# A change to a kernel

A Trainium2 kernel in raw Bass. Each change is traced through the code before it is run; then its result is given, and at the end why.

## The inputs

From the reference program:

~~~python
kernel_name = 'mk_recurrent_d4_jaxref_r8_752bb3'
~~~

The reference program's inputs, by name, type and shape:

~~~text
L0_attn_query: float32 [4, 1024, 128]
L0_attn_in_proj_w: float32 [384, 128]
L0_attn_out_proj_w: float32 [128, 128]
L0_ffn_W_r: float32 [128, 128]
L0_ffn_W_k: float32 [128, 128]
L0_ffn_W_v: float32 [128, 128]
L0_ffn_mu_r: float32 [128]
L0_ffn_mu_k: float32 [128]
L1_attn_Wq: float32 [128, 128]
L1_attn_bq: float32 [128]
L1_attn_Wk: float32 [128, 128]
L1_attn_bk: float32 [128]
L1_attn_Wv: float32 [128, 128]
L1_attn_bv: float32 [128]
L1_attn_Wo: float32 [128, 128]
L1_attn_bo: float32 [128]
L1_ffn_Wg: float32 [128, 8]
L1_ffn_bg: float32 [8]
L1_ffn_W1: float32 [8, 128, 256]
L1_ffn_b1: float32 [8, 256]
L1_ffn_W2: float32 [8, 256, 128]
L1_ffn_b2: float32 [8, 128]
L2_attn_Wq: float32 [128, 128]
L2_attn_bq: float32 [128]
L2_attn_Wk: float32 [128, 128]
L2_attn_bk: float32 [128]
L2_attn_Wv: float32 [128, 128]
L2_attn_bv: float32 [128]
L2_attn_Wo: float32 [128, 128]
L2_attn_bo: float32 [128]
L2_attn_W1: float32 [128, 512]
L2_attn_b1: float32 [512]
L2_attn_W2: float32 [512, 128]
L2_attn_b2: float32 [128]
L2_attn_g1: float32 [128]
L2_attn_beta1: float32 [128]
L2_attn_g2: float32 [128]
L2_attn_beta2: float32 [128]
L2_ffn_gate_w: float32 [128, 8]
L2_ffn_gate_b: float32 [8]
L2_ffn_w1: float32 [8, 128, 512]
L2_ffn_b1: float32 [8, 512]
L2_ffn_w2: float32 [8, 512, 128]
L2_ffn_b2: float32 [8, 128]
L3_attn_ln_w: float32 [128]
L3_attn_ln_b: float32 [128]
L3_attn_in_proj_w: float32 [644, 128]
L3_attn_conv_w: float32 [384, 4]
L3_attn_conv_b: float32 [384]
L3_attn_dt_bias: float32 [4]
L3_attn_A_log: float32 [4]
L3_attn_Dvec: float32 [4]
L3_attn_rms_w: float32 [256]
L3_attn_out_proj_w: float32 [128, 256]
L3_ffn_wqkv: float32 [2, 128, 1536]
L3_ffn_q_scale: float32 [2, 64]
L3_ffn_k_scale: float32 [2, 64]
L3_ffn_wo: float32 [2, 512, 128]
L3_ffn_ln_g: float32 [2, 128]
L3_ffn_ln_b: float32 [2, 128]
L3_ffn_w1: float32 [2, 128, 682]
L3_ffn_b1: float32 [2, 682]
L3_ffn_w2: float32 [2, 341, 128]
L3_ffn_b2: float32 [2, 128]
~~~

## The kernel

This version passes the check below. Parts that the changes do not touch are left out, as marked.

~~~python
from contextlib import ExitStack, contextmanager
import numpy as np
import concourse.bass as bass
from concourse import mybir
F32 = mybir.dt.float32
BF16 = mybir.dt.bfloat16
U32 = mybir.dt.uint32
ALU = mybir.AluOpType
ACT = mybir.ActivationFunctionType
AX = mybir.AxisListType
B, T, C = 4, 1024, 128
P = 128
NT = T // P
HALF = 512
NH, DH = 16, 8
GH = 4
# ... lines 17 to 110 left out
def constants():
# ... lines 112 to 123 left out
    parts += [("local_qk", np.where((k2 > q) | (q - k2 > 64), -BIG, 0.0)),
              ("shift", (k == q + 1) * 1.0), ("carry", ((q == P - 1) & (k == 0)) * 1.0), ("tri", (q <= k) * 1.0), ("ones", np.ones((P, P))),
# ... lines 126 to 137 left out
class Net:
# ... lines 139 to 145 left out
    def phase(self, kind, names):
        self.n += 1
        sems, mem = ExitStack(), ExitStack()
        S = {n: sems.enter_context(self.nc.semaphore(f"{kind}_{n}_{self.n}")) for n in names}
        self.stale, before = self.stale_next, self.sems_before
# ... lines 151 to 154 left out
        if before is not None:
# ... lines 156 to 162 left out
    def psum(self, name, shape, dt=F32):
        return self.mem.enter_context(self.nc.psum_tensor(f"{name}_{self.n}", shape, dt))
# ... lines 165 to 167 left out
def weave(*streams):
    heads = [[next(s, None), s] for s in streams]
    while True:
        left = [h for h in heads if h[0] is not None]
        if not left:
# ... lines 173 to 178 stand in the diff
        @block.sync
        def _(sp):
            for dst, src in net.loads:
                sp.dma_start(dst, src).then_inc(S["landed"], 16)
            sp.wait_ge(S["landed"], 16 * len(net.loads))
        @block.vector
        def _(dve):
            dve.wait_ge(S["landed"], 16 * len(net.loads))
            for dst, src in net.casts:
                nc.vector.tensor_copy(dst, src).then_inc(S["done"], 1)
            nc.vector.memset(net.count[:, :], 0.0).then_inc(S["done"], 1)
def layer_norm(net, src, dst_tok=None, dst_ch=None, gamma=None, beta=None, load=None, settle=None):
    nc = net.nc
    with net.phase("ln", ["landed", "stat", "var", "std", "rstd", "norm", "turned"]) as (S, blk):
        st = net.tmp("st", [P, NT, 6])
        mv = net.tmp("mv", [P, NT, 2])
        std = net.tmp("std", [P, NT])
# ... lines 196 to 201 stand in the diff
            @block.sync
            def _(sp):
                net.clear_previous(sp)
                if settle is not None:
                    sp.wait_ge(net.early[settle], 16 * PIECES)
                if load is not None:
                    sp.dma_start(src[:, :, :], load).then_inc(S["landed"], 16)
            @block.vector
            def _(dve):
                if load is not None:
# ... lines 212 to 226 left out
            def _(act):
                act.wait_ge(S["var"], NT + 1)
                nc.scalar.activation(std[:, :], std[:, :], ACT.Sqrt).then_inc(S["std"], 1)
                if dst_ch is not None:
                    for i in range(2):
                        act.wait_ge(S["turned"], i + 1)
                        if gamma is None:
                            nc.scalar.activation(dst_ch[:, i * HALF:(i + 1) * HALF], turn[:, i, :], ACT.Identity)
                        else:
                            nc.scalar.activation(dst_ch[:, i * HALF:(i + 1) * HALF], turn[:, i, :], ACT.Identity,
# ... lines 237 to 242 stand in the diff
                        last = nc.tensor.transpose(turn[:, t // 4, t % 4 * P:(t % 4 + 1) * P], out[:, t, :], net.ident)
                        if t % 4 == 3:
                            last.then_inc(S["turned"], 1)
@contextmanager
def attention_memory(net):
    with ExitStack() as keep:
        def kept(name, shape, dt=F32):
            return keep.enter_context(net.nc.sbuf_tensor(f"{name}_{net.n}", shape, dt))
        net.qs = [kept(f"qs{i}", [P, 2, GH, HALF], BF16) for i in range(2)]
        net.ks = [kept(f"ks{i}", [P, GH, T], BF16) for i in range(2)]
        net.prob = kept("prob", [P, PROBS, GH, HALF])
        net.vst = kept("vst", [P, 2, NT, GH, 32])
        net.mhalf = kept("mhalf", [P, 2, GH, 4, 2])
        net.mrow = kept("mrow", [P, 2, GH * 4])
        net.neg = kept("neg", [GH * 4, 2, 3, P], BF16)
        net.nrest = kept("nrest", [GH * 4, P])
        net.osb = kept("osb", [P, 2, HALF])
        net.rec = kept("rec", [P, 4, GH])
        net.small = kept("ffn_small", [P, SMALL])
# ... lines 262 to 264 left out
def load_stack(net, sp, g, landed):
    for r in range(3):
        for i in range(2):
            sp.dma_start(net.qs[g % 2][24 * r:24 * r + 24, i, :, :],
                         net.q_scr[GH * g:GH * g + GH, :, :, i * HALF:(i + 1) * HALF].rearrange("h a d t -> (a d) h t")).then_inc(landed, 16)
        sp.dma_start(net.ks[g % 2][24 * r:24 * r + 24, :, :],
# ... lines 271 to 277 stand in the diff
        self.land = 17.0 if rope else 12.0
        flat = net.prob[:, :, :, :].rearrange("p b h c -> p (b h c)")
        self.part = [net.qs[1][:, :, :, :].rearrange("p i h c -> p (i h c)")[:, 0:3 * T].rearrange("p (a t) -> p a t", a=3),
# ... lines 281 to 285 left out
        self.S, self.pa, self.pb, self.pv = S, pa, pb, pv
    def tensor(self, pe):
        nc, S, w = self.net.nc, self.S, self.w
        for u, (m, c) in enumerate(self.units):
            yield 0.2 + 1.8 * u
            x = self.src_ch[:, c * HALF:(c + 1) * HALF]
            if u >= 2:
                pe.wait_ge(S["value"], u - 1)
# ... lines 294 to 296 left out
            last.then_inc(S["product"], 1)
        for t in range(NT):
# ... lines 299 to 302 left out
            if t % 4 == 3:
                last.then_inc(S["vmm"], 1)
    def vector(self, dve):
        net, nc, S, bias, bias_s = self.net, self.net.nc, self.S, self.bias, self.bias_s
        ta, tb, rest = self.ta, self.tb, self.rest
        for u, (m, c) in enumerate(self.units):
            cs = slice(c * HALF, (c + 1) * HALF)
            yield 2.0 + 1.9 * u
            dve.wait_ge(S["product"], u + 1)
            if self.rope:
                bq = 0.0 if bias is None else bias["qk"[m]]
                bs = 0.0 if bias_s is None else bias_s["qk"[m]]
                if u >= 2:
                    dve.wait_ge(S["sum"], u - 1)
                nc.vector.scalar_tensor_tensor(out=tb[:, u % 2, :], in0=self.pb[u % 2], scalar=bs, in1=net.rope_sin[:, cs],
                                               op0=ALU.add, op1=ALU.mult).then_inc(S["s"], 1)
                nc.vector.scalar_tensor_tensor(out=rest[:, u, :], in0=self.pa[u % 2], scalar=bq, in1=net.rope_cos[:, cs],
                                               op0=ALU.add, op1=ALU.mult).then_inc(S["value"], 1)
                dve.wait_ge(S["s"], u + 1)
                dve.wait_ge(S["value"], u + 1)
                nc.vector.tensor_tensor(ta[:, u, :], rest[:, u, :], tb[:, u % 2, :], ALU.add).then_inc(S["sum"], 1)
            else:
                nc.vector.tensor_scalar(ta[:, u, :], self.pa[u % 2], bias["qk"[m]], None, ALU.add).then_inc(S["value"], 1)
        for i in range(2):
            yield 10.5 + i
            dve.wait_ge(S["vmm"], i + 1)
            dst = net.v_tok[:, 4 * i:4 * i + 4, :]
            src = self.pv[i].rearrange("p (t c) -> p t c", t=4)
            if bias is None:
                nc.vector.tensor_copy(dst, src).then_inc(S["vout"], 1)
            else:
                nc.vector.tensor_tensor(dst, src, bias["v"].unsqueeze(1).broadcast_to([P, 4, C]), ALU.add).then_inc(S["vout"], 1)
    def scalar(self, act):
        nc, S, part = self.net.nc, self.S, self.part
        steps = sorted([(3.5 + 1.9 * u, 0, u) for u in range(4)] + [(6.3 + 1.9 * u, 1, u) for u in range(4)])
        for at, a, u in steps:
# ... lines 339 to 341 left out
            if a == 0:
                act.wait_ge(S["sum" if self.rope else "value"], u + 1)
                nc.scalar.activation(part[m][:, 0, cs], self.ta[:, u, :], ACT.Copy).then_inc(S["p1"], 1)
            else:
                act.wait_ge(S["r1"], u + 1)
                nc.scalar.activation(part[m][:, 1, cs], self.rest[:, u, :], ACT.Copy).then_inc(S["p2"], 1)
    def gpsimd(self, pool):
        net, nc, S, part = self.net, self.net.nc, self.S, self.part
        yield -1.0
        nc.gpsimd.memset(net.ks[0][64:96, :, :].bitcast(U32), 0x3F803F80).then_inc(S["ones"], 1)
        pool.wait_ge(S["ones"], 1)
        steps = sorted([(4.7 + 1.9 * u, 0, u) for u in range(4)] + [(7.4 + 1.9 * u, 1, u) for u in range(4)])
        for at, a, u in steps:
# ... lines 355 to 357 left out
            if a == 0:
                pool.wait_ge(S["p1"], u + 1)
                nc.gpsimd.tensor_tensor(self.rest[:, u, :], self.ta[:, u, :], part[m][:, 0, cs], ALU.subtract).then_inc(S["r1"], 1)
            else:
                pool.wait_ge(S["p2"], u + 1)
                nc.gpsimd.tensor_tensor(part[m][:, 2, cs], self.rest[:, u, :], part[m][:, 1, cs], ALU.subtract).then_inc(S["p3"], 1)
        yield self.land + 6.0
        pool.wait_ge(S["k_others"], 16 * 5)
        pool.wait_ge(S["v_ready"], 2)
        nc.gpsimd.memset(net.ks[1][64:96, :, :].bitcast(U32), 0x3F803F80).then_inc(S["ones1"], 1)
        pool.wait_ge(S["ones1"], 1)
    def transfers(self, sp):
        net, S, part = self.net, self.S, self.part
        ks, qs = net.ks[0], net.qs[0]
        first, others = slice(0, GH * DH), slice(GH * DH, C)
        yield -1.0
        sp.wait_ge(S["p3"], 2)
        for a in range(5):
            sp.dma_start(net.k_scr[0:GH, a], part[1][first, a % 3, :]).then_inc(S["k_first"], 16)
        sp.wait_ge(S["ones"], 1)
# ... lines 378 to 384 stand in the diff
            for a in range(3):
                sp.dma_start(net.q_scr[0:GH, a, :, cs], part[0][first, a, cs]).then_inc(S["q_first"], 16)
            sp.wait_ge(S["q_first"], 48 * (i + 1))
            for r in range(3):
                sp.dma_start(qs[24 * r:24 * r + 24, i, :, :],
                             net.q_scr[0:GH, :, :, cs].rearrange("h a d t -> (a d) h t")).then_inc(S[("first", "second")[i]], 16)
        for a in range(5):
            sp.dma_start(net.k_scr[GH:NH, a], part[1][others, a % 3, :]).then_inc(S["k_others"], 16)
        for a in range(3):
            sp.dma_start(net.q_scr[GH:NH, a], part[0][others, a, :]).then_inc(S["stored"], 16)
        sp.wait_ge(S["stored"], 16 * 3)
        sp.wait_ge(S["ones1"], 1)
        load_stack(net, sp, 1, S["stack1"])
class Clock:
    def __init__(self, marks):
        self.marks = marks
    def at(self, y):
        return y + sum(n for m, n in self.marks if m <= y)
    def inside(self, i, share):
        return self.marks[i][0] + sum(n for _, n in self.marks[:i]) + 0.99 * share * self.marks[i][1]
NEG = 5.0
def attention_layer(net, mode, scale, proj, ffn):
# ... lines 407 to 456 left out
        _, kt, q0, q1 = blocks[b]
# ... lines 458 to 512 left out
    for i, (_, kind, e, _) in enumerate(side):
# ... lines 514 to 517 left out
    with net.phase("att", names + proj.names + ffn.names) as (S, blk):
        net.stale_next = net.stale_next + ffn.used_up
        qs, ks, prob, vst, mhalf, mrow, neg, nrest, osb, rec = (net.qs, net.ks, net.prob, net.vst, net.mhalf, net.mrow, net.neg,
                                                                net.nrest, net.osb, net.rec)
        ps_st = net.psum("ps_st", [P, 3, HALF])
        ps_o = net.psum("ps_o", [P, HALF])
        mx = net.psum("mx", [P, 2, HALF])
        ffn.bank = net.psum("ff", [P, 2, HALF])
        proj.start(S, [ps_st[:, 0, :], ps_st[:, 1, :]], [mx[:, 0, :], mx[:, 1, :]], [ps_st[:, 2, :], ps_o[:, :]])
        ffn.start(S, clock)
        ffn.calm = [clock.at(y) + 0.8 for y in begin[:NB]]
# ... lines 529 to 531 left out
        def transfers(sp):
            yield -2.0
            net.clear_previous(sp)
            for e, (g, hf) in enumerate(batches):
# ... lines 536 to 543 left out
                if hf == 0 and 1 <= g and g + 1 < NG:
                    yield clock.at(begin[e]) + 0.6
                    sp.wait_ge(S["scores"], GH * (closes[e - 1] + 1))
                    load_stack(net, sp, g + 1, stack[(g + 1) % 2])
            sp.wait_ge(S["neg_landed"], 48 * NB)
        def scores(pe):
            def values(b):
# ... lines 551 to 556 left out
                pe.wait_ge(S["exped"], GH * (b + 1))
                for a, z in pieces[b]:
                    for h in range(GH):
# ... lines 560 to 562 left out
            for b, (e, kt, q0, q1) in enumerate(blocks):
                g, hf = batches[e]
                for h in range(GH):
                    u = GH * b + h
# ... lines 567 to 569 left out
                    if u == 0:
                        pe.wait_ge(S["value"], 4)
                        pe.wait_ge(S["vout"], 2)
# ... lines 573 to 575 left out
                    last = nc.tensor.matmul(ps_st[:, u % 3, 0:q1 - q0], ks[g % 2][0:KR, h, kt * P:(kt + 1) * P],
                                            qs[g % 2][0:KR, hf, h, q0 - hf * HALF:q1 - hf * HALF], start=True, stop=not masks)
                    for j, (m, a, z, c0, c1) in enumerate(masks):
                        last = nc.tensor.matmul(ps_st[:, u % 3, c0:c1], net.ident_bf, m[:, a:z], start=False, stop=(j == len(masks) - 1))
                    last.then_inc(S["scores"], 1)
                    if h == 3 and b >= 1:
                        yield values_at(b - 1)
# ... lines 583 to 588 stand in the diff
                yield at
                if i >= 2:
                    pe.wait_ge(S["mx_used"], i - 1)
                elif proj.rope:
                    pe.wait_ge(S["s"], 3 + i)
                bank = mx[:, i % 2, :]
                if kind == "fill":
                    t, k0, k1, h0, heads, _ = fills[e][n]
# ... lines 597 to 603 stand in the diff
                    if e == 1 and n == 0:
                        pe.wait_ge(S["second"], 16 * 3)
                    masks = max_masks(t, k0, k1)
                    for j in range(heads):
                        last = nc.tensor.matmul(bank[:, j * w:(j + 1) * w], qs[g % 2][0:R, hf, h0 + j, (t - 4 * hf) * P:(t - 4 * hf + 1) * P],
                                                ks[g % 2][0:R, h0 + j, k0:k1], start=True, stop=not masks)
                        for k, (m, a, z, c0, c1) in enumerate(masks):
                            last = nc.tensor.matmul(bank[:, j * w + c0:j * w + c1], net.ident_bf, m[:, a:z], start=False,
                                                    stop=(k == len(masks) - 1))
                    last.then_inc(S["mx_full"], 1)
                elif kind == "max":
                    pe.wait_ge(S["combined"], e + 1)
                    nc.tensor.transpose(bank[0:GH * 4, 0:P], mrow[:, hf, :], net.ident).then_inc(S["mx_full"], 1)
# ... lines 617 to 621 left out
        def exponentials(act):
            for b, (e, kt, q0, q1) in enumerate(blocks):
                for h in range(GH):
                    u = GH * b + h
                    yield score_at(b, h)
                    act.wait_ge(S["scores"], u + 1)
                    if u == 0:
                        act.wait_ge(S["p3"], 4)
                    if h == 0 and b >= PROBS:
                        act.wait_ge(S["summed"], b - PROBS + 1)
                    nc.scalar.activation(prob[:, b % PROBS, h, 0:q1 - q0], ps_st[:, u % 3, 0:q1 - q0], ACT.Exp,
# ... lines 633 to 642 left out
        def reductions(dve):
# ... lines 644 to 647 left out
            for i, (at, kind, e, n) in enumerate(side):
# ... lines 649 to 659 left out
                elif kind == "max":
# ... lines 661 to 664 left out
                    m = bank[0:GH * 4, 0:P]
# ... lines 666 to 678 left out
                else:
                    dve.wait_ge(S["mx_full"], i + 1)
                    dve.wait_ge(S["mx_used"], i)
                    o = bank.rearrange("p (t h c) -> p t h c", t=4, h=GH)
# ... lines 683 to 685 left out
                    dst = net.ctx_tok[:, 4 * hf:4 * hf + 4, g * GH * DH:(g + 1) * GH * DH].rearrange("p t (h d) -> p t h d", h=GH)
                    nc.vector.tensor_tensor(dst, o[:, :, :, 0:DH], rec[:, :, :].unsqueeze(3).broadcast_to([P, 4, GH, DH]),
                                            ALU.mult).then_inc(S["mx_used"], 1)
        def stationary_values(pool):
            yield max(proj.land, 14.0)
            pool.wait_ge(S["p3"], 4)
# ... lines 692 to 695 left out
            for g in range(NG):
                yield clock.at(begin[2 * g - 2] + 3.0) if g >= 2 else max(proj.land, 14.0) + 1.0
                if g == 0:
                    pool.wait_ge(S["vout"], 2)
                if g >= 2:
                    pool.wait_ge(S["summed"], closes[2 * g - 3] + 1)
                nc.gpsimd.tensor_copy(vst[:, g % 2, :, :, 0:DH],
                                      net.v_tok[:, :, g * GH * DH:(g + 1) * GH * DH].rearrange(
                                          "p t (h d) -> p t h d", h=GH)).then_inc(S["v_ready"], 1)
        with blk as block:
            @block.sync
            def _(sp):
# ... lines 708 to 714 stand in the diff
            @block.vector
            def _(dve):
                weave(reductions(dve), proj.vector(dve), ffn.vector(dve))
            @block.gpsimd
            def _(pool):
                weave(stationary_values(pool), proj.gpsimd(pool), ffn.gpsimd(pool))
def linear_tok(net, src_tok, w, dst_tok, bias=None, plus=None):
    nc = net.nc
    with net.phase("lin", ["turned", "ch", "product", "added"]) as (S, blk):
        turn = net.psum("turn", [P, 2, HALF])
        out = net.psum("out", [P, 2, HALF])
        ch = net.tmp("ch", [P, T])
        with blk as block:
            @block.sync
            def _(sp):
                net.clear_previous(sp)
            @block.tensor
            def _(pe):
                for i in range(2):
                    for j in range(4):
                        last = nc.tensor.transpose(turn[:, i, j * P:(j + 1) * P], src_tok[:, 4 * i + j, :], net.ident)
                    last.then_inc(S["turned"], 1)
                for i in range(2):
                    pe.wait_ge(S["ch"], i + 1)
                    for j in range(4):
                        t = 4 * i + j
                        last = nc.tensor.matmul(out[:, i, j * C:(j + 1) * C], ch[:, t * P:(t + 1) * P], w, start=True, stop=True)
                    last.then_inc(S["product"], 1)
            @block.scalar
            def _(act):
                for i in range(2):
                    act.wait_ge(S["turned"], i + 1)
                    nc.scalar.activation(ch[:, i * HALF:(i + 1) * HALF], turn[:, i, :], ACT.Copy).then_inc(S["ch"], 1)
            @block.vector
            def _(dve):
                for i in range(2):
                    dve.wait_ge(S["product"], i + 1)
                    d = dst_tok[:, 4 * i:4 * i + 4, :]
                    o = out[:, i, :].rearrange("p (t c) -> p t c", t=4)
                    if bias is None:
                        nc.vector.tensor_copy(d, o).then_inc(S["added"], 1)
                    else:
                        nc.vector.tensor_tensor(d, o, bias.unsqueeze(1).broadcast_to([P, 4, C]), ALU.add).then_inc(S["added"], 1)
                if plus is not None:
                    dve.wait_ge(S["added"], 2)
                    nc.vector.tensor_tensor(dst_tok[:, :, :], dst_tok[:, :, :], plus[:, :, :], ALU.add).then_inc(S["added"], 1)
def gate_update(net, g_tok):
# ... lines 762 to 768 stand in the diff
            @block.scalar
            def _(act):
                for i in range(2):
                    nc.scalar.activation(act_g[:, 4 * i:4 * i + 4, :], g_tok[:, 4 * i:4 * i + 4, :], ACT.Silu).then_inc(S["silu"], 1)
            @block.vector
            def _(dve):
                for i in range(2):
                    ts = slice(4 * i, 4 * i + 4)
                    dve.wait_ge(S["silu"], i + 1)
                    nc.vector.tensor_tensor(act_g[:, ts, :], act_g[:, ts, :], net.s_tok[:, ts, :], ALU.mult).then_inc(S["product"], 1)
                    dve.wait_ge(S["product"], i + 1)
                    nc.vector.tensor_tensor(net.x_tok[:, ts, :], net.x_tok[:, ts, :], act_g[:, ts, :], ALU.add).then_inc(S["sum"], 1)
# ... lines 781 to 784 left out
        self.net, self.out_tok, self.used_up = net, out_tok, []
# ... lines 786 to 792 left out
        self.S = S
    def transfers(self, sp):
        net, S = self.net, self.S
# ... lines 796 to 805 left out
        net, nc, S, W = self.net, self.net.nc, self.S, self.net.W
# ... lines 807 to 829 left out
        nc, S = self.net.nc, self.S
# ... lines 831 to 839 left out
        nc, S, W = self.net.nc, self.S, self.net.W
# ... lines 841 to 874 left out
class Router:
# ... lines 876 to 882 left out
        net, S, E = self.net, self.S, self.E
# ... lines 884 to 889 left out
        S = self.S
        yield 2.0
        act.wait_ge(S["ff_soft"], 3)
        self.net.nc.scalar.activation(self.lg, self.lg, ACT.Exp, scale=1.0 / temp).then_inc(S["ff_exp"], 1)
    def route_vector(self, dve, gate_b):
        net, nc, S, E = self.net, self.net.nc, self.S, self.E
# ... lines 896 to 899 left out
        nc.vector.tensor_tensor(lg, self.bank[:, 0, 0:NT * E].rearrange("p (t e) -> p t e", e=E),
                                gate_b.unsqueeze(1).broadcast_to([P, NT, E]), ALU.add).then_inc(S["ff_soft"], 1)
# ... lines 902 to 933 left out
        self.net, self.out_tok = net, out_tok
# ... lines 935 to 949 left out
        self.S, self.clock = S, clock
# ... lines 951 to 955 left out
        net, S = self.net, self.S
# ... lines 957 to 963 left out
        net, nc, S, E = self.net, self.net.nc, self.S, self.E
# ... lines 965 to 1005 left out
        nc, S = self.net.nc, self.S
# ... lines 1007 to 1018 left out
        net, nc, S, W, E = self.net, self.net.nc, self.S, self.net.W, self.E
# ... lines 1020 to 1063 left out
def relu_ffn(net):
# ... lines 1065 to 1067 left out
    with net.phase("relu_ffn", ["hid", "act", "outp", "biased", "sum"]) as (S, blk):
# ... lines 1069 to 1071 left out
        with blk as block:
            @block.sync
            def _(sp):
                net.clear_previous(sp)
            @block.tensor
            def _(pe):
                for u, (c, j) in enumerate(units):
                    if u >= 4:
                        pe.wait_ge(S["act"], u - 3)
                    nc.tensor.matmul(ph[:, u % 4, :], W("l2_w1")[:, j * P:(j + 1) * P], net.in_ch[:, c * HALF:(c + 1) * HALF],
                                     start=True, stop=True).then_inc(S["hid"], 1)
                for c in range(2):
                    pe.wait_ge(S["act"], FB * (c + 1))
                    for t in range(4 * c, 4 * c + 4):
                        for j in range(FB):
                            last = nc.tensor.matmul(po[:, c, t % 4 * C:(t % 4 + 1) * C], h[:, j, t * P:(t + 1) * P],
                                                    W("l2_w2", FB, j), start=(j == 0), stop=(j == FB - 1))
                    last.then_inc(S["outp"], 1)
            @block.scalar
            def _(act):
                for u, (c, j) in enumerate(units):
                    act.wait_ge(S["hid"], u + 1)
                    nc.scalar.activation(h[:, j, c * HALF:(c + 1) * HALF], ph[:, u % 4, :], ACT.Relu,
                                         bias=W("l2_b1", FB, j)).then_inc(S["act"], 1)
            @block.vector
            def _(dve):
                nc.vector.tensor_tensor(net.s_tok[:, :, :], net.s_tok[:, :, :], W("l2_b2").unsqueeze(1).broadcast_to([P, NT, C]),
                                        ALU.add).then_inc(S["biased"], 1)
                dve.wait_ge(S["biased"], 1)
                for c in range(2):
                    ts = slice(4 * c, 4 * c + 4)
                    dve.wait_ge(S["outp"], c + 1)
                    nc.vector.tensor_tensor(net.s_tok[:, ts, :], po[:, c, :].rearrange("p (t c) -> p t c", t=4),
                                            net.s_tok[:, ts, :], ALU.add).then_inc(S["sum"], 1)
class SwitchFfn(Router):
# ... lines 1107 to 1112 left out
        self.net, self.out_tok = net, out_tok
# ... lines 1114 to 1137 left out
        self.S, self.clock = S, clock
# ... lines 1139 to 1145 left out
        net, S = self.net, self.S
# ... lines 1147 to 1153 left out
        net, nc, S, E, CAP = self.net, self.net.nc, self.S, self.E, self.CAP
# ... lines 1155 to 1172 left out
    def vector(self, dve):
        net, nc, S, E, CAP = self.net, self.net.nc, self.S, self.E, self.CAP
# ... lines 1175 to 1178 left out
        nc.vector.tensor_tensor(mask, net.K("iota8").unsqueeze(1).broadcast_to([P, NT, E]),
                                net.top_i[:, :, 0:1].broadcast_to([P, NT, E]), ALU.is_equal).then_inc(S["ff_mask"], 1)
# ... lines 1181 to 1225 left out
        nc, S, CAP, FB = self.net.nc, self.S, self.CAP, self.FB
# ... lines 1227 to 1237 left out
    def tensor(self, pe):
        net, nc, S, W, E, CAP, FB = self.net, self.net.nc, self.S, self.net.W, self.E, self.CAP, self.FB
# ... lines 1240 to 1245 left out
        nc.tensor.matmul(self.bank[:, 0, tot:2 * tot], net.K("ones"), masks, start=True, stop=True).then_inc(S["ff_cum"], 1)
# ... lines 1247 to 1298 left out
def mamba(net, tables):
# ... lines 1300 to 1303 left out
    with ExitStack() as keep:
# ... lines 1305 to 1314 left out
        with net.phase("m_proj", ["zero", "pre", "padded", "conv", "silu", "turned", "tok", "zmm", "z", "dtmm", "step", "exp", "ln", "nega"]) as (S, blk):
# ... lines 1316 to 1320 left out
            v = net.tmp("v", [P, NT, H])
            na = net.tmp("na", [P, H])
            pp = net.psum("pp", [P, 2, HALF])
# ... lines 1324 to 1329 stand in the diff
                m = blocks[j][1]
                act.wait_ge(S["conv"], 4 * (j + 1))
                nc.scalar.activation(dest[j], acc[0:m, j % 2, :], ACT.Silu).then_inc(S["silu"], 1)
# ... lines 1333 to 1339 left out
            with blk as block:
                @block.sync
                def _(sp):
                    net.clear_previous(sp)
                @block.gpsimd
                def _(pool):
                    nc.gpsimd.memset(xp[:, :, 0:3], 0.0).then_inc(S["zero"], 1)
                @block.tensor
                def _(pe):
# ... lines 1349 to 1367 left out
                    for k, (j, i) in enumerate(turns):
                        m = blocks[j][1]
                        pe.wait_ge(S["silu"], j + 1)
                        if k >= 2:
                            pe.wait_ge(S["tok"], k - 1)
                        for q in range(4):
# ... lines 1374 to 1379 stand in the diff
                    nc.scalar.activation(e[:, :, :], e[:, :, :], ACT.Exp, scale=-1.0).then_inc(S["exp"], 1)
                    nc.scalar.activation(na[:, :], W("l3_alog"), ACT.Exp).then_inc(S["nega"], 1)
                    act.wait_ge(S["step"], 3)
# ... lines 1383 to 1398 left out
                def _(dve):
                    dve.wait_ge(S["dtmm"], 1)
                    nc.vector.tensor_tensor(u[:, :, :], pdt[:, :, :], W("l3_dtb").unsqueeze(1).broadcast_to([P, NT, H]), ALU.add).then_inc(S["step"], 1)
# ... lines 1402 to 1420 left out
                    step(nc.vector.scalar_tensor_tensor(out=da[:, :, :], in0=dt[:, :, :], scalar=-1.0,
                                                        in1=na[:, :].unsqueeze(1).broadcast_to([P, NT, H]), op0=ALU.mult, op1=ALU.mult))
# ... lines 1423 to 1435 left out
        with net.phase("m_decay", ["cums", "step", "exp", "state0"]) as (S, blk):
# ... lines 1437 to 1439 left out
            wend = kept("m_wend", [P, NT, H])
            xdt = kept("m_xdt", [P, NT, DI])
            xw = kept("m_xw", [P, NT, DI])
# ... lines 1443 to 1448 stand in the diff
                    net.clear_previous(sp)
                @block.tensor
                def _(pe):
# ... lines 1452 to 1457 stand in the diff
                    p_tot = pcum[:, NT * H:2 * NT * H].rearrange("p (t h) -> p t h", h=H)
                    wide = lambda a: a[:, :, :].rearrange("p t h -> p (t h)").unsqueeze(2).broadcast_to([P, NT * H, D])
                    heads = lambda a: a[:, :, :].rearrange("p t (h d) -> p (t h) d", h=H)
# ... lines 1461 to 1471 left out
                def _(act):
                    act.wait_ge(S["step"], 3)
                    nc.scalar.activation(ecum[:, :, :], cum[:, :, :], ACT.Exp).then_inc(S["exp"], 1)
                    nc.scalar.activation(wend[:, :, :], wend[:, :, :], ACT.Exp).then_inc(S["exp"], 1)
                    nc.scalar.activation(etot[:, :, :], etot[:, :, :], ACT.Exp).then_inc(S["exp"], 1)
        with net.phase("m_scan", ["skip", "skipped", "gated", "sq", "rows", "diff", "decay", "gmm", "mt", "intra", "inter", "smm", "scaled", "state", "part", "y"]) as (S, blk):
# ... lines 1478 to 1482 left out
            pr = net.psum("pr", [P, 2, H, P])
            pg = net.psum("pg", [P, 2, HALF])
            py = net.psum("py", [P, 2, HALF])
            pn = net.psum("pn", [P, 2, HALF])
            with blk as block:
                @block.sync
                def _(sp):
                    net.clear_previous(sp)
                @block.gpsimd
                def _(pool):
                    for t in range(NT):
                        nc.gpsimd.tensor_tensor(x_tok[:, t, :].rearrange("p (h d) -> p h d", h=H), x_tok[:, t, :].rearrange("p (h d) -> p h d", h=H),
                                                W("l3_dv").unsqueeze(2).broadcast_to([P, H, D]), ALU.mult).then_inc(S["skip"], 1)
                        pool.wait_ge(S["skip"], t + 1)
                        pool.wait_ge(S["y"], t + 1)
                        nc.gpsimd.tensor_tensor(y_tok[:, t, :], y_tok[:, t, :], x_tok[:, t, :], ALU.add).then_inc(S["skipped"], 1)
                        pool.wait_ge(S["skipped"], t + 1)
                        nc.gpsimd.tensor_tensor(y_tok[:, t, :], y_tok[:, t, :], z_tok[:, t, :], ALU.mult).then_inc(S["gated"], 1)
                    pool.wait_ge(S["gated"], NT)
# ... lines 1502 to 1532 left out
                def _(act):
                    def squares(t):
                        act.wait_ge(S["gated"], t + 1)
                        if t >= 2:
                            act.wait_ge(S["sq"], t - 1)
                        nc.scalar.activation(junk[:, t % 2, :], y_tok[:, t, :], ACT.Square, accum_out=ss[:, t:t + 1]).then_inc(S["sq"], 1)
                    for t in range(NT):
                        act.wait_ge(S["diff"], t + 1)
                        nc.scalar.activation(ex[:, t % 2, :, :], ex[:, t % 2, :, :], ACT.Exp).then_inc(S["decay"], 1)
                        if t >= 3:
                            squares(t - 3)
                    for t in range(NT - 3, NT):
                        squares(t)
# ... lines 1546 to 1589 left out
                def _(sp):
                    net.clear_previous(sp)
                    sp.dma_start(net.tabs[:, :, :], tables).then_inc(S["tabs"], 16)
                    sp.wait_ge(S["tabs"], 16)
# ... lines 1594 to 1611 left out
                def _(act):
                    act.wait_ge(S["step"], 1)
                    nc.scalar.activation(ss[:, :], ss[:, :], ACT.Sqrt).then_inc(S["std"], 1)
                    for k in range(4):
                        act.wait_ge(S["turned"], k + 1)
                        nc.scalar.activation(ych[:, k % 2, k // 2 * HALF:(k // 2 + 1) * HALF], pt[:, k, :], ACT.Copy).then_inc(S["ch"], 1)
# ... lines 1618 to 1639 left out
            def _(sp):
                net.clear_previous(sp)
            @block.tensor
            def _(pe):
                for t in range(NT):
                    last = nc.tensor.matmul(ps[:, t, :], net.K("shift"), src[:, t, HC:C], start=True, stop=(t == 0))
                    if t > 0:
                        last = nc.tensor.matmul(ps[:, t, :], net.K("carry"), src[:, t - 1, HC:C], start=False, stop=True)
                last.then_inc(S["mm"], 1)
            @block.scalar
            def _(act):
                nc.scalar.activation(dst[:, :, 0:HC], src[:, :, 0:HC], ACT.Copy).then_inc(S["low"], 1)
            @block.vector
            def _(dve):
                dve.wait_ge(S["mm"], 1)
                nc.vector.tensor_copy(dst[:, :, HC:C], ps[:, :, :]).then_inc(S["high"], 1)
def local_block(net, d):
# ... lines 1657 to 1662 left out
    with ExitStack() as keep:
# ... lines 1664 to 1669 left out
        with net.phase("l_qkv", ["turned", "first", "ch_lo", "ch_hi", "qkmm", "vmm", "sq", "v", "sums", "kstd", "qstd", "prod", "rot", "clamp",
# ... lines 1671 to 1685 left out
            with blk as block:
# ... lines 1687 to 1702 left out
                def _(pe):
# ... lines 1704 to 1729 left out
                    pe.wait_ge(S["first"], 1)
                    for n, (m, g, i) in enumerate(pairs):
# ... lines 1732 to 1747 left out
                        nc.tensor.matmul(pv[:, n % 2, :], ch[:, n * P:(n + 1) * P], W(f"l3_wqkv{d}")[:, 2 * IN:3 * IN], start=True,
                                         stop=True).then_inc(S["vmm"], 1)
# ... lines 1750 to 1756 left out
                def _(act):
# ... lines 1758 to 1766 left out
                    for n in range(NT):
# ... lines 1768 to 1774 left out
                        act.wait_ge(S["vmm"], n + 1)
# ... lines 1776 to 1779 left out
                def _(dve):
# ... lines 1781 to 1793 left out
                    nc.vector.memset(ch[high, 0:1], 0.0).then_inc(S["first"], 1)
# ... lines 1795 to 1821 left out
                def _(pool):
                    for n in range(NT):
                        for s in range(2):
                            pool.wait_ge(S["prod"], 4 * n + s + 3)
                            nc.gpsimd.tensor_tensor(o[:, n % 4, s, :], o[:, n % 4, s, :], x[:, n % 2, s, :],
                                                    (ALU.subtract, ALU.add)[s]).then_inc(S["rot"], 1)
        with net.phase("l_att", ["zero", "s", "raw", "max", "exp", "exped", "tp", "copied", "o", "inv", "norm"]) as (S, blk):
# ... lines 1829 to 1840 left out
            def normalise(dve, t):
# ... lines 1842 to 1847 left out
                nc.vector.tensor_tensor(o_tok[:, t, :].rearrange("p (h d) -> p h d", h=H), po[:, t % 2, :].rearrange("p (h d) -> p h d", h=H),
                                        inv[:, :].unsqueeze(2).broadcast_to([P, H, D]), ALU.mult).then_inc(S["norm"], 1)
            with blk as block:
                @block.sync
                def _(sp):
                    net.clear_previous(sp)
                @block.tensor
                def _(pe):
                    def scores(u):
# ... lines 1857 to 1880 left out
                    def weigh(w):
# ... lines 1882 to 1886 left out
                        first = 1 if t == 0 else 0
# ... lines 1888 to 1904 left out
                def _(act):
                    for u, (t, g) in enumerate(units):
                        lo = lows(t)
                        act.wait_ge(S["max"], u + 1)
                        if u >= 2:
                            act.wait_ge(S["tp"], 2 * (u - 1))
                        if g == 0 and t >= 2:
                            act.wait_ge(S["inv"], t - 1)
                        for i in range(4):
                            c = at(i)
                            nc.scalar.activation(pr[:, u % 2, c, lo:2 * P], ps[:, u % 2, c, lo:2 * P], ACT.Exp, bias=nm[:, u % 2, c:c + 1],
                                                 scale=rq[:, t * H + 4 * g + c:t * H + 4 * g + c + 1],
                                                 accum_out=den[:, t % 2, 4 * g + i:4 * g + i + 1]).then_inc(S["exped"], 1)
                @block.vector
                def _(dve):
                    def maxima(u):
                        t, g = units[u]
                        dve.wait_ge(S["s"], u + 1)
                        if u >= 2:
                            dve.wait_ge(S["exped"], 4 * (u - 1))
                        nc.vector.tensor_reduce(nm[:, u % 2, :], ps[:, u % 2, :, lows(t):2 * P], AX.X, ALU.max, negate=True).then_inc(S["raw"], 1)
                        dve.wait_ge(S["raw"], u + 1)
                        nc.vector.tensor_tensor(nm[:, u % 2, :], nm[:, u % 2, :], rq[:, t * H + 4 * g:t * H + 4 * g + 4], ALU.mult).then_inc(S["max"], 1)
# ... lines 1928 to 1941 left out
        with net.phase("l_wo", ["turned", "ch", "mm", "sum"]) as (S, blk):
# ... lines 1943 to 1945 left out
            with blk as block:
                @block.sync
                def _(sp):
                    net.clear_previous(sp)
                @block.tensor
                def _(pe):
# ... lines 1952 to 1958 left out
                    for t in range(NT):
# ... lines 1960 to 1962 left out
                        if t >= 2:
                            pe.wait_ge(S["sum"], t - 1)
# ... lines 1965 to 1969 left out
                def _(act):
                    for t in range(NT):
                        act.wait_ge(S["turned"], t + 1)
                        if t >= 2:
                            act.wait_ge(S["mm"], t - 1)
                        nc.scalar.activation(och[:, t % 2, :], pt[:, t % 2, :], ACT.Copy).then_inc(S["ch"], 1)
                @block.vector
                def _(dve):
                    for t in range(NT):
                        dve.wait_ge(S["mm"], t + 1)
                        nc.vector.tensor_tensor(net.xn_tok[:, t, :], po[:, t % 2, 0:C], net.xn_tok[:, t, :], ALU.add).then_inc(S["sum"], 1)
    shift_tokens(net, net.xn_tok, net.ctx_tok)
    layer_norm(net, net.ctx_tok, None, net.in_ch, gamma=W(f"l3_lg{d}"), beta=W(f"l3_lb{d}"))
    units = [(c, j) for c in range(2) for j in range(3)]
    with net.phase("l_ffn", ["mm", "gelu", "hid", "outp", "biased", "sum"]) as (S, blk):
# ... lines 1985 to 1989 left out
        with blk as block:
            @block.sync
            def _(sp):
                net.clear_previous(sp)
# ... lines 1994 to 2010 left out
            def _(act):
                for u, (c, j) in enumerate(units):
                    c0, m = hb[j]
                    act.wait_ge(S["mm"], u + 1)
                    if u >= 2:
                        act.wait_ge(S["hid"], u - 1)
                    nc.scalar.activation(gg[0:m, u % 2, :], pg[0:m, u % 2, :], ACT.Gelu, bias=W(f"l3_b1g{d}", 3, j)[0:m, :]).then_inc(S["gelu"], 1)
            @block.vector
            def _(dve):
# ... lines 2020 to 2028 left out
                for c in range(2):
                    dve.wait_ge(S["outp"], c + 1)
                    nc.vector.tensor_tensor(net.xn_tok[:, 4 * c:4 * c + 4, :], po[:, c, :].rearrange("p (t c) -> p t c", t=4),
                                            net.xn_tok[:, 4 * c:4 * c + 4, :], ALU.add).then_inc(S["sum"], 1)
LAYERS = 4
def build(nc, x, out, packs, streams, consts, const_where, local):
    ctx = ExitStack()
    with ctx:
        net = Net(nc, ctx)
        resident = [net.sbuf(f"w{i}", [P, p.shape[1]]) for i, (p, _) in enumerate(packs)]
        net.streams = streams
        net.stream = net.sbuf("stream", [P, max(p.shape[1] for p, _ in streams)])
# ... lines 2041 to 2052 left out
        net.W, net.K = W, K
        net.loads = [(table[:, :], consts)] + [(b[:, :], p) for b, (p, _) in zip(resident, packs)]
        net.ident, net.rope_cos, net.rope_sin = K("ident"), K("rope_cos"), K("rope_sin")
        net.casts = []
# ... lines 2057 to 2061 left out
        net.ident_bf = exact_bf16("ident")
        net.later_qk, net.later_kq = exact_bf16("later_qk"), exact_bf16("later_kq")
        net.band_qk, net.band_kq = exact_bf16("band_qk"), exact_bf16("band_kq")
        net.local_qk = exact_bf16("local_qk")
        net.x_tok = net.sbuf("x_tok", [P, NT, C])
        net.xn_tok = net.sbuf("xn_tok", [P, NT, C])
        net.s_tok = net.sbuf("s_tok", [P, NT, C])
        net.g_tok = net.sbuf("g_tok", [P, NT, C])
        net.ctx_tok = net.sbuf("ctx_tok", [P, NT, C])
        net.v_tok = net.sbuf("v_tok", [P, NT, C])
        net.top = net.sbuf("top", [P, NT, 8])
        net.top_i = net.sbuf("top_i", [P, NT, 8])
        net.count = net.sbuf("count", [P, 8])
        net.xn_ch = net.sbuf("xn_ch", [P, T])
        net.in_ch = net.sbuf("in_ch", [P, T])
        net.q_scr = nc.dram_tensor("q_scr", [NH, 3, DH, T], BF16, kind="Internal").ap()
        net.k_scr = nc.dram_tensor("k_scr", [NH, 5, DH, T], BF16, kind="Internal").ap()
        net.y_scr = nc.dram_tensor("y_scr", [T, C], F32, kind="Internal").ap()
        load_constants(net)
        root = DH ** -0.5
        with nc.Fori(0, B) as b:
            rows = x[b].rearrange("(t p) c -> p t c", p=P)
            layer_norm(net, net.x_tok, None, net.xn_ch, load=rows)
            with attention_memory(net):
                proj = Projection(net, net.xn_ch, {k: W("l0_w" + k) for k in ("q", "qs", "k", "ks", "v")}, rope=True)
# ... lines 2087 to 2089 left out
            if LAYERS >= 2:
                layer_norm(net, net.x_tok, None, net.xn_ch)
                with attention_memory(net):
                    proj = Projection(net, net.xn_ch, {k: W("l1_w" + k) for k in ("q", "k", "v")},
# ... lines 2094 to 2097 left out
            if LAYERS >= 3:
                layer_norm(net, net.x_tok, net.xn_tok, net.xn_ch)
                layer_norm(net, net.xn_tok, None, net.in_ch, gamma=W("l2_g1"), beta=W("l2_be1"))
                with attention_memory(net):
                    proj = Projection(net, net.in_ch, {k: W("l2_w" + k) for k in ("q", "qs", "k", "ks", "v")},
# ... lines 2103 to 2120 left out
        def _(sp):
            net.clear_previous(sp)
            sp.dma_start(dst, net.x_tok[:, :, :]).then_inc(S["written"], 16)
            sp.wait_ge(S["written"], 16)
    with net.phase("end", []) as (S, blk), blk as block:
        @block.sync
        def _(sp):
            net.clear_previous(sp)
    net.end_of_row()
def kernel(**inputs):
# ... lines 2131 to 2134 left out
    def feed(name, a):
        arrays[name] = np.ascontiguousarray(a)
        return nc.dram_tensor(name, arrays[name].shape, mybir.dt.from_np(arrays[name].dtype), kind="ExternalInput").ap()
# ... lines 2138 to 2153 left out
~~~

## The check

Each version is built for the chip and then run in the instruction-level simulator with its race detector on. The run must end, and the outputs must be finite and agree with the reference within bounds. A version can fail by a data race, a semaphore race, a deadlock, NaN or inf, wrong values, a read of memory that it has not written, or a refusal by the build. The simulator fills memory that was never written with NaN and refuses most reads of bytes that still belong to an earlier tile.

## Change 1, to the kernel above

~~~diff
--- before.py
+++ after.py
@@ -173,6 +173,9 @@
             return
         first = min(left, key=lambda h: h[0])
         first[0] = next(first[1], None)
+def keep_clock(net, bank, n):
+    for _ in range(n):
+        net.nc.tensor.matmul(bank, net.ident_bf, net.ident_bf.unsqueeze(1).broadcast_to([P, 4, P]), start=True, stop=True)
 def load_constants(net):
     nc = net.nc
     with net.phase("load", ["landed", "done"]) as (S, blk), blk as block:
@@ -196,6 +199,7 @@
         rstd = net.tmp("rstd", [P, NT])
         out = net.tmp("nrm", [P, NT, C]) if dst_tok is None else dst_tok
         turn = net.psum("turn", [P, 2, HALF])
+        spare = net.psum("spare", [P, HALF])
         if settle is not None:
             net.stale_next = net.stale_next + [net.early[settle]]
         with blk as block:
@@ -237,6 +241,7 @@
                                                  scale=gamma, bias=beta)
             @block.tensor
             def _(pe):
+                keep_clock(net, spare[:, :], 8 if load is None else 16)
                 if dst_ch is not None:
                     for t in range(NT):
                         pe.wait_ge(S["norm"], t + 1)
@@ -271,7 +276,7 @@
                      net.k_scr[GH * g:GH * g + GH, r:r + 3].rearrange("h a d t -> (a d) h t")).then_inc(landed, 16)
 STACKED = 16 * (6 + 3)
 class Projection:
-    names = ["product", "s", "value", "sum", "p1", "r1", "p2", "p3", "vmm", "vout", "ones", "k_first", "q_first", "first", "second", "k_others", "ones1"]
+    names = ["product", "s", "value", "sum", "p1", "r1", "p2", "p3", "vmm", "vout", "ones", "k_first", "q_first", "first", "second", "k_landed", "k_others", "ones1"]
     def __init__(self, net, src_ch, w, bias=None, bias_s=None, rope=False):
         self.net, self.src_ch, self.w, self.bias, self.bias_s, self.rope = net, src_ch, w, bias, bias_s, rope
         self.units = [(m, c) for m in (1, 0) for c in range(2)]
@@ -378,7 +383,7 @@
         sp.wait_ge(S["k_first"], 16 * 5)
         for r in range(3):
             sp.dma_start(ks[24 * r:24 * r + 24, :, :],
-                         net.k_scr[0:GH, r:r + 3].rearrange("h a d t -> (a d) h t")).then_inc(S["first"], 16)
+                         net.k_scr[0:GH, r:r + 3].rearrange("h a d t -> (a d) h t")).then_inc(S["k_landed"], 16)
         for i in range(2):
             cs = slice(i * HALF, (i + 1) * HALF)
             sp.wait_ge(S["p3"], 3 + i)
@@ -583,6 +588,11 @@
                         values(b - 1)
             yield values_at(len(blocks) - 1)
             values(len(blocks) - 1)
+        def warming(pe):
+            yield proj.land - 0.5
+            pe.wait_ge(S["value"], 4)
+            pe.wait_ge(S["k_landed"], 48)
+            keep_clock(net, ps_st[:, 0, :], 14)
         def maxima(pe):
             for i, (at, kind, e, n) in enumerate(side):
                 g, hf = batches[e]
@@ -597,7 +607,8 @@
                     w = k1 - k0
                     if hf == 0 and n == 0:
                         if g == 0:
-                            pe.wait_ge(S["first"], 16 * 6)
+                            pe.wait_ge(S["k_landed"], 48)
+                            pe.wait_ge(S["first"], 48)
                             pe.wait_ge(S["vmm"], 2)
                         else:
                             pe.wait_ge(stack[g % 2], stacked(g))
@@ -708,7 +719,7 @@
                 weave(transfers(sp), proj.transfers(sp), ffn.transfers(sp))
             @block.tensor
             def _(pe):
-                weave(scores(pe), maxima(pe), proj.tensor(pe), ffn.tensor(pe))
+                weave(scores(pe), warming(pe), maxima(pe), proj.tensor(pe), ffn.tensor(pe))
             @block.scalar
             def _(act):
                 weave(exponentials(act), proj.scalar(act), ffn.scalar(act))
@@ -762,7 +773,11 @@
     nc = net.nc
     with net.phase("gate", ["silu", "product", "sum"]) as (S, blk):
         act_g = net.tmp("act_g", [P, NT, C])
+        spare = net.psum("spare", [P, HALF])
         with blk as block:
+            @block.tensor
+            def _(pe):
+                keep_clock(net, spare[:, :], 12)
             @block.sync
             def _(sp):
                 net.clear_previous(sp)
@@ -1324,6 +1339,7 @@
             pt = net.psum("pt", [P, 2, HALF])
             pz = net.psum("pz", [P, 2, HALF])
             pdt = net.psum("pdt", [P, NT, H])
+            spare = net.psum("spare", [P, HALF])
             dest = [xs[:, 0, :], xs[:, 1, :], b_ch[:, :], c_ch[:, :]]
             turns = [(j, i) for j in range(3) for i in range(2)]
             def silu(act, j):
@@ -1374,6 +1390,7 @@
                             last = nc.tensor.transpose(pt[:, k % 2, q * m:(q + 1) * m], dest[j][:, (4 * i + q) * P:(4 * i + q + 1) * P],
                                                        net.ident[0:m, 0:m])
                         last.then_inc(S["turned"], 1)
+                    keep_clock(net, spare[:, :], 12)
                 @block.scalar
                 def _(act):
                     act.wait_ge(S["step"], 2)
@@ -1443,6 +1460,7 @@
             state = kept("m_state", [N, 2, DI])
             ss = kept("m_ss", [P, NT])
             pcum = net.psum("pcum", [P, HALF])
+            spare = net.psum("spare", [P, HALF])
             with blk as block:
                 @block.sync
                 def _(sp):
@@ -1452,6 +1470,7 @@
                     flat = da[:, :, :].rearrange("p t h -> p (t h)")
                     nc.tensor.matmul(pcum[:, 0:NT * H], net.K("tri"), flat, start=True, stop=True)
                     nc.tensor.matmul(pcum[:, NT * H:2 * NT * H], net.K("ones"), flat, start=True, stop=True).then_inc(S["cums"], 1)
+                    keep_clock(net, spare[:, :], 12)
                 @block.vector
                 def _(dve):
                     p_cum = pcum[:, 0:NT * H].rearrange("p (t h) -> p t h", h=H)
~~~

### Trace

1. The hunks in order.
 - `keep_clock(net, bank, n)` is new: n matmuls with `ident_bf` as stationary and `ident_bf.unsqueeze(1).broadcast_to([P, 4, P])` as moving operand, into `bank`.
 - `layer_norm`: new PSUM `spare` [P, 512], and 8 or 16 matmuls at the head of the PE stream.
 - `Projection.names`: adds `k_landed`.
 - `Projection.transfers`: the three `ks` loads increment `k_landed` instead of `first`.
 - Attention: new stream `warming`, 14 matmuls into `ps_st[:, 0, :]` after `value` 4 and `k_landed` 48.
 - `maxima`: `first` 96 becomes `k_landed` 48 and `first` 48.
 - The PE `weave` gains `warming`.
 - `gate_update`: new `spare`, a new PE block, 12 matmuls.
 - `m_proj` and `m_decay`: new `spare`, and 12 matmuls at the end of the PE stream.

2. Operands of `keep_clock`. The stationary is [128, 128] bf16. The moving operand is 128 partitions by 4 × 128 = 512 columns, with a zero step over the 4. The output is 512 fp32 = 2048 bytes, one bank, which is the limit that the Trainium skill gives for one matmul. `ident_bf` already serves as stationary in `nc.tensor.matmul(ps_st[:, u % 3, c0:c1], net.ident_bf, m[:, a:z], ...)`. Both operands start at partition 0 of the same tensor. Moving shape [P, 4, P] against output [P, 512] has equal element counts; whether the builder wants equal ranks is not printed. `start=True` overwrites, so no stale PSUM value enters. `ident_bf` is produced in the load phase through `net.casts`, before the `Fori`, so every use finds it written.

3. PSUM in `layer_norm` and `gate_update`. `turn` takes 2 × 2048 bytes and `spare` 2048: three banks of eight. Gate has only `spare`. Names carry `_{self.n}`, so the repeated `spare` stays distinct between phases. Nobody reads `spare`. Scalar touches `turn` only, in other banks, so no bank is shared with the PE filler. The transposes follow on the same PE queue, where matmuls complete in program order.

4. Does the filler outlive its phase? It has no increment, and the next phase may place another tensor on those bytes. The printed `layer_norm` also has `nc.scalar.activation(dst_ch[...], turn[:, i, :], ACT.Identity)` with no increment, and the next attention phase's PE reads `src_ch` with no wait on Scalar in its printed lines. Thus the kernel depends on the block's end to order unfinished engine work. The body of the phase's exit is left out, but the filler asks no more of it than that activation does.

5. PSUM in `m_proj`. `pp`, `pt` and `pz` are 2 banks each: 12288 bytes. `pdt` is [P, NT, H] fp32. In `m_scan`, `pr` is [P, 2, H, 128] beside three pairs, so `pr` may use at most 4096 bytes: H is at most 4, and `pdt` at most 8 × 4 × 4 = 128 bytes. Is `acc` a further PSUM tensor? It feeds `dest[j]`, which is sliced up to column 1024, so its two slots are at least 2 × 4096 bytes; added to 12288 they would exceed 16384, even before the change. Hence `acc` is in SBUF. With `pdt` padded to a bank, the total is 7 + 1 = 8 banks, exactly 16384 bytes. If the allocator packed densely, `spare` would start 128 bytes into a bank and cross its end; its alignment is not printed. This remains a small open risk.

6. `m_proj` and `m_decay` order. In `m_proj` the filler stands after the last transpose has incremented `turned`, so no wait depends on it. In `m_decay` it follows `.then_inc(S["cums"], 1)` and writes `spare`, not `pcum`, which Vector is reading. Two banks there.

7. The split semaphore. Before: `first` received 3 + 3 DMAs, 96. Now `k_landed` receives 3 × 16 = 48, and `S[("first", "second")[i]]` gives `first` 48 at i = 0 and `second` 48 at i = 1. `maxima` waits 48 and 48, the full totals, so no partial count is met by a mix of DMAs. `second` keeps `16 * 3`. A leftover wait on `first` at 96 would hang; none is printed, and the lines between 536 and 543 are not visible. The name reaches the phase through `names + proj.names + ffn.names`, so it exists for PE and sync alike.

8. `warming` against the projection's PSUM. `pa` is `ps_st` banks 0 and 1, `pb` is `mx`, `pv` is `ps_st` bank 2 and `ps_o`. Bank 0 is written by PE for u = 0 and 2 and read by the operations that increment `value`: the `scalar_tensor_tensor` on `self.pa[u % 2]` with rope, the `tensor_scalar` without. `value` reaches 4 only after u = 3, so both reads of bank 0 are complete at `pe.wait_ge(S["value"], 4)`. Does anything unread live there? V values are in bank 2 and `ps_o`. No conflict.

9. `warming` against scores. Scores u = 0 also targets bank 0 and Exp reads it after `scores` 1. `warming` yields at 16.5 with rope, 11.5 without. `score_at` is left out; block 0's scores need the negated maxima, whose first fill needs the landed stacks, so they belong after `land`. PE order then puts all 14 fillers before the first score.

10. Can `warming` hang PE? `value` 4 needs products issued at 0.2, 2.0, 3.8 and 5.6, all earlier in the weave. `k_landed` needs `p3` 2 (pool at 9.3, from products 1 and 2), `ones` (pool at -1) and `k_first` 80 (five DMAs). Sync issues these before waiting on `p3` 3. Nothing in that chain needs a PE instruction after `warming`. If the hidden V matmuls stood later than 11.5 they would merely be delayed, since `value` precedes `vmm` on Vector.

11. Weighing. No race, hang or wrong value follows from the printed lines. The riskiest new access is the write of `ps_st[:, 0, :]` in `warming`, closed by `pe.wait_ge(S["value"], 4)`. What remains is a build refusal over `spare` in `m_proj` or the rank of the moving operand, neither shown. The forecast is that the check passes.

Verdict before the run: it passes the check (chance of passing: 83 in 100).

### Result

The version passed the check. It also gave the right result on a Trainium2 chip.

## Why change 1 passed

A near version failed with a semaphore race:

~~~text
SemaphoreRace: SP (I-236) increments semaphore 142:att_first_3 from 48 to 64 and is not ordered after PE (I-365)'s wait for it >= 48, which can be met by SP (I-228) (incremented it to 16), SP (I-229) (incremented it to 32), SP (I-230) (incremented it to 48) and also by SP (I-229) (incremented it to 32), SP (I-230) (incremented it to 48) and this update: on hardware the wait may pass after either.
~~~

From that version to this one:

~~~diff
--- before.py
+++ after.py
@@ -277,5 +277,5 @@
 STACKED = 16 * (6 + 3)
 class Projection:
-    names = ["product", "s", "value", "sum", "p1", "r1", "p2", "p3", "vmm", "vout", "ones", "k_first", "q_first", "first", "second", "k_others", "ones1"]
+    names = ["product", "s", "value", "sum", "p1", "r1", "p2", "p3", "vmm", "vout", "ones", "k_first", "q_first", "first", "second", "k_landed", "k_others", "ones1"]
     def __init__(self, net, src_ch, w, bias=None, bias_s=None, rope=False):
         self.net, self.src_ch, self.w, self.bias, self.bias_s, self.rope = net, src_ch, w, bias, bias_s, rope
@@ -384,5 +384,5 @@
         for r in range(3):
             sp.dma_start(ks[24 * r:24 * r + 24, :, :],
-                         net.k_scr[0:GH, r:r + 3].rearrange("h a d t -> (a d) h t")).then_inc(S["first"], 16)
+                         net.k_scr[0:GH, r:r + 3].rearrange("h a d t -> (a d) h t")).then_inc(S["k_landed"], 16)
         for i in range(2):
             cs = slice(i * HALF, (i + 1) * HALF)
@@ -592,5 +592,5 @@
             yield proj.land - 0.5
             pe.wait_ge(S["value"], 4)
-            pe.wait_ge(S["first"], 48)
+            pe.wait_ge(S["k_landed"], 48)
             keep_clock(net, ps_st[:, 0, :], 14)
         def maxima(pe):
@@ -608,5 +608,6 @@
                     if hf == 0 and n == 0:
                         if g == 0:
-                            pe.wait_ge(S["first"], 16 * 6)
+                            pe.wait_ge(S["k_landed"], 48)
+                            pe.wait_ge(S["first"], 48)
                             pe.wait_ge(S["vmm"], 2)
                         else:
~~~

The weak point is the new mid-sequence wait in `warming`. It is meant to follow only the three `ks` loads, yet in the near version those loads and the three `qs` loads for i = 0 all increment `S["first"]`, and `pe.wait_ge(S["first"], 48)` asks for half of the total of 96. The message names the three increments to 16, 32 and 48 (I-228, I-229, I-230) and a later one from 48 to 64 (I-236). Since nothing orders I-236 after the wait, nor after the three increments that the wait counts, the wait can also be met by I-229, I-230 and I-236, with I-228 outstanding. I-228 to I-230 are likely the `ks` loads and I-236 the first `qs` load.

Here the `ks` loads have `k_landed` to themselves: 3 × 16 = 48, the full count, so the wait can be met in one way only. `first` keeps the three i = 0 loads, also 48. `maxima` waits for both totals, so its first matmuls still follow all six loads.

The rule comes from the message, and the Trainium skill's DMA page agrees: with DMAs in flight sharing one semaphore, an intermediate value does not tell which bytes have landed. The kernel before the change was protected by waiting for the whole `16 * 6`.

The trace in hindsight. The forecast was right. Step 7 decided it: `k_landed` 48 and `first` 48 are each full totals, "so no partial count is met by a mix of DMAs", which is exactly the near version's fault. Step 8 closes the bank 0 write with `value` 4.



Step 5 left the placement of `spare` in `m_proj` open, and step 2 the rank of the moving operand; the pass settles both for this build. Step 4 rested on the unprinted phase exit, step 9 on the unprinted `score_at`, and step 10 partly on the unprinted times of the value matmuls. The run met no fault in those places.

To carry over. When a change adds a wait for some of the DMAs that increment a semaphore, check whether later DMAs on the same semaphore can be issued both before that wait has passed and before the DMAs that it counts have landed; if so, the count does not identify which transfers landed. A semaphore that only the awaited DMAs increment, waited for at its full total, is sound.
